# A change to a kernel

A Trainium2 kernel in raw Bass. Each change is traced through the code before it is run; then its result is given, and at the end why.

## The inputs

From the reference program:

~~~python
kernel_name = 'mk_xattn_ffn_d1_seqx_r8_15c625'
~~~

The reference program's inputs, by name, type and shape:

~~~text
x: float32 [64, 128, 128]
ctx_1024: float32 [64, 120, 128]
mask_BxS2_bf0: bool [64, 120]
L0_xattn_wq: float32 [128, 128]
L0_xattn_bq: float32 [128]
L0_xattn_wk: float32 [128, 128]
L0_xattn_bk: float32 [128]
L0_xattn_wv: float32 [128, 128]
L0_xattn_bv: float32 [128]
L0_xattn_wo: float32 [128, 128]
L0_xattn_bo: float32 [128]
L0_ffn_gate_w: float32 [128, 8]
L0_ffn_bias: float32 [8]
L0_ffn_up_w: float32 [8, 128, 512]
L0_ffn_up_b: float32 [8, 512]
L0_ffn_down_w: float32 [8, 512, 128]
L0_ffn_down_b: float32 [8, 128]
L0_ffn_sw_up: float32 [128, 512]
L0_ffn_sb_up: float32 [512]
L0_ffn_sw_down: float32 [512, 128]
L0_ffn_sb_down: float32 [128]
~~~

## The kernel

This version passes the check below. Parts that the changes do not touch are left out, as marked.

~~~python
from contextlib import ExitStack
import numpy as np
import concourse.bass as bass
from concourse import mybir
F32 = mybir.dt.float32
F32R = mybir.dt.float32r
BF16 = mybir.dt.bfloat16
U8 = mybir.dt.uint8
I32 = mybir.dt.int32
ALU = mybir.AluOpType
ACT = mybir.ActivationFunctionType
AX = mybir.AxisListType
NB, LQ, LK, D = 64, 128, 120, 128
NE, FF = 8, 512
GB = 4
NG = NB // GB
T = GB * LQ
TK = GB * LK
BIG = float(2.0 ** 100)
EPS = 1e-5
SCALE = float(1.0 / np.sqrt(8.0))
TOK = NB * LQ
NFULL = 2 * TOK // T
NHALF = NE - 1
NT = NFULL + NHALF
ROOMS = [q for h in range(NE) for q in [(h * NFULL // NE + j, False) for j in range(NFULL // NE)] + ([(h, True)] if h < NHALF else [])]
REGION = TOK + T
XROWS = NE * REGION + (NE - 1) * T
RW = 140
R_W, R_F, R_ID, R_PAD = 128, 136, 137, 138
WW = 2064
W_UPL, W_DNH, W_DNL, W_UPB, W_DNB, W_F, W_OH = 512, 1024, 1536, 2048, 2052, 2053, 2056
LATE_BATCH = {
# ... lines 34 to 41 left out
LATE_GROUP = {
# ... lines 43 to 46 left out
LATE_PORTION = {
# ... lines 48 to 52 left out
TILE_FROM = (14.7, 40.06, 45.42, 68.76, 94.58, 231.86, 246.49, 347.29, 351.04, 363.66, 377.84)
PORTIONS = ((0, 2), (2, 4), (4, 6), (6, 8), (8, 10), (10, 12), (12, 14), (14, 15), (15, 16))
NPOR = len(PORTIONS)
PORTION_OF = [p for p, (a, z) in enumerate(PORTIONS) for _ in range(a, z)]
PB = 4 * max(z - a for a, z in PORTIONS)
NRB = 4
EARLY = len(TILE_FROM) - 1
TILES = ([("shared", n) for n in range(EARLY)] + [("routed", r) for r in range(NT)]
# ... lines 61 to 63 left out
PARTS = [GB // 2 if kind == "routed" and ROOMS[r][1] else GB for kind, r in TILES]
RPARTS = PARTS[R0:R0 + NT]
FINS = [ti for ti, (kind, _) in enumerate(TILES) if kind == "shared"]
FIN_FROM, FIN_STEP, FIN_STEP_LAST = 20.0, 3.6, 2.6
NX, NP, RG, NWT, NXT, NWS, NYO, NF, NFX = 5, 8, 5, 4, 3, 7, 3, 10, 15
NFS = 5
C_ID, C_TRIL, C_PRIO, C_MJ, C_SEL, C_EPS = 0, 128, 256, 264, 268, 272
NV = 2 * NE + 1
C_BASE, C_TAU, C_TAV, C_SUB, C_EO, C_REG, C_TOK, C_PAD, C_N = 274, 282, 322, 362, 402, 420, 438, 502, 506
KB = LK // 4
HW = 9
HEAD_AT = (0, 23, 46, 96)
RANK, SCAN = 18, 5
def constants():
# ... lines 78 to 89 left out
    c[:, C_EO:C_EO + NV] = 128 * np.append(np.tile(np.arange(NE), 2), NE - 1)
    c[:, C_REG:C_REG + NV] = REGION * np.append(np.tile(np.arange(NE), 2), NE)
# ... lines 92 to 94 left out
def mask_constants():
    c = np.zeros((4, 32, 4, 128), np.float32)
    key = KB * np.arange(4)[None, :, None] + np.arange(KB)[:, None, None]
    c[:, 0:KB] = np.where(key > np.arange(128), -BIG, 0.0)
    c[:, KB] = 1.0
    one = np.zeros((4, 32, 32), np.float32)
    one[:, 0:KB, 0:KB] = np.eye(KB)
    return c.reshape(128, 512), one.reshape(128, 32)
def stage_order():
    plan = []
    end = 448.0
    def us(time, stage, n, i=0):
        plan.append((time, len(plan), stage, n, i))
    def at(slot, stage, n, i=0):
        us(7.0 * slot, stage, n, i)
    for slot, stage in ((-9, "km"), (-7.1, "zeros"), (-6.4, "masks"), (-6.3, "ids"), (-3.15, "zeros2"), (-3.1, "vis"), (-3.0, "bo")):
# ... lines 111 to 181 left out
        for (stage, i), time in zip((("er", 0), ("route", 0), ("route", 1), ("rank", 0), ("place", 0), ("route", 2)), times):
# ... lines 183 to 187 left out
    def quarter(x):
        if x < 4 * EARLY:
            ti = max(int(x // 4), 0)
            return end + TILE_FROM[ti] + (x / 4 - ti) * (TILE_FROM[ti + 1] - TILE_FROM[ti])
        ti = min(int(x // 4), len(TILES))
        rows = sum(PARTS[EARLY:ti]) + (x / 4 - ti) * (PARTS[ti] if ti < len(TILES) else GB)
        return end + TILE_FROM[EARLY] + 1.6 * rows
    for ti, (kind, n) in enumerate(TILES):
        def on(k, stage, i=0, ti=ti):
            us(quarter(4 * ti + k), stage, ti, i)
# ... lines 198 to 215 left out
    for f, ti in enumerate(FINS):
        time = done[-1] + (FIN_STEP if done[-1] < last else FIN_STEP_LAST) if f else quarter(4 * LATE0) + FIN_FROM
        time = max(time, quarter(4 * ti + 9.0))
        done.append(time)
        load = done[f - NF] + .2 if f >= NF else quarter(4 * LATE0 + 9) + .01 * f
        plan.append((done[f - NFX] + .55 if f >= NFX else quarter(4 * LATE0) - 90 + 7 * f, len(plan), "f_x", f, 0))
        plan.append((load, len(plan), "f_load", f, 0))
        plan.append((time - 2.2, len(plan), "fsum", f, 0))
        plan.append((time - .4, len(plan), "sum", f, 0))
        plan.append((time, len(plan), "fin", f, 0))
        plan.append((time + .5, len(plan), "out", f, 0))
    return [(s, n, i) for _, _, s, n, i in sorted(plan)]
EMPTIES = {"xT": ("xTs", 1), "k": ("k", 1), "q": ("q", 1), "V": ("V", 1), "A": ("max", 4), "nmT": ("nmTs", 1),
           "B": ("exp", 4), "PV": ("us", 1), "tz": ("norm", 1), "tO": ("oTs", 1), "wo": ("x1", 1), "x2T": ("x2Ts", 1), "router": ("router", 1),
           "rank": ("place", 1), "up": ("gelu", 1), "down": ("ye", 1), "t_xT": ("t_xs", 1), "yT": ("yo", 1), "sum": ("fin", 1), "bo": ("bo", 1), "vis": ("vis", 1)}
def bank_table(order):
    scores, others, table = [(i, None) for i in range(5)], [(i, None) for i in range(5, 8)], {}
    freed_by = {v: k for k, (v, _) in EMPTIES.items()}
    tiles = False
    def pool(stage):
        return scores if tiles or stage in ("A", "B") else others
    for stage, n, i in order:
# ... lines 238 to 240 left out
        if stage in EMPTIES and not (stage == "down" and i):
            table[stage, n, i] = [pool(stage).pop(0) for _ in range(EMPTIES[stage][1])]
        if stage in freed_by:
# ... lines 244 to 249 left out
def xattn_moe_kernel(nc, x, ctxT, mask, maskT, wqT, wkT, wvT, woT, bqT, bkT, bvT, bo, gate_w, gbias,
                     up_w, down_w, wtail, sw_up, sb_upT, sw_down, sb_downT, consts, causal, unit, out):
    m_dram = nc.dram_tensor("m_scratch", (NB, LK), BF16, kind="Internal").ap()
    x1_dram = nc.dram_tensor("x1_scratch", (TOK, D), F32, kind="Internal").ap()
    xs_dram = nc.dram_tensor("xs_scratch", (XROWS, RW), F32, kind="Internal").ap()
    y_dram = nc.dram_tensor("y_scratch", (2 * TOK + NT * T, D), F32, kind="Internal").ap()
    w_dram = nc.dram_tensor("w_scratch", (NE * 128, WW), F32, kind="Internal").ap()
    order = stage_order()
    bank_of = bank_table(order)
    def fin_group(f):
        return TILES[FINS[f]][1]
    with ExitStack() as ctx:
        def sb(name, shape, dt=F32):
            return ctx.enter_context(nc.sbuf_tensor(name, shape, dt))
        def sem(name):
            return ctx.enter_context(nc.semaphore(name))
        def f(ap):
            return ap.bitcast(F32)
        banks = [ctx.enter_context(nc.psum_tensor(f"bank{i}", [128, 512], F32)) for i in range(8)]
# ... lines 269 to 348 left out
        shb = sb("shb", [128, 8])
        stg_ = [x2t[:, 12, :], x2t[:, 13, :]]
        wrow = x2t[:, 8:12, :].rearrange("p a b -> p (a b)")
        wtmp = sb("wtmp", [128, 4, NE])
        ws_ = [sb(f"ws{i}", [128, 4]) for i in range(NWS)]
        ti_ = [sb(f"ti{i}", [128, 4], I32) for i in range(NWS)]
        second = sb("second", [128, 4])
        place = sb("place", [128, 4])
        am = sb("am", [128, 4])
        ar = sb("ar", [128, 4])
        gf_ = [sb(f"gf{i}", [128, T]) for i in range(2)]
        ye_ = [sb(f"ye{i}", [128, T]) for i in range(2)]
        xh_ = [sb(f"xh{i}", [128, T], F32R) for i in range(2)]
        xl_ = [sb(f"xl{i}", [128, T], F32R) for i in range(2)]
        gh_ = [sb(f"gh{i}", [128, T], F32R) for i in range(RG)]
        gl_ = [sb(f"gl{i}", [128, T], F32R) for i in range(3)]
        with ExitStack() as attention:
            def asb(name, shape, dt=F32):
                return attention.enter_context(nc.sbuf_tensor(name, shape, dt))
# ... lines 368 to 373 left out
            kT_ = [asb(f"kT{i}", [128, TK]) for i in range(3)]
        def room(name, floats, used):
            if floats > used:
                sb(name, [128, floats - used])
        ge = kblk_[0][0:1, :, :, :].rearrange("p b j k -> p (b j k)")[:, 0:NT * (NV + 1)].rearrange("p (t e) -> p t e", t=NT)
        ohe = kblk_[1][0:1, :, :, :].rearrange("p b j k -> p (b j k)")[:, 0:NT * NV].rearrange("p (t e) -> p t e", t=NT)
        pre = qblk_[0][0:1, :, :, :].rearrange("p b j k -> p (b j k)")[:, 0:NT * NV].rearrange("p (t e) -> p t e", t=NT)
        xt_ = [sb(f"xt{i}", [128, 4, RW]) for i in range(NXT)]
        wt_ = [sb("wt0", [128, WW], F32R)]
        fx_ = [sb(f"fx{i}", [128, GB, 128]) for i in range(NFX - 7)]
        room("room_k", 2 * 16 * (LK + LQ), NXT * 4 * RW + WW + (NFX - 7) * T)
        yo_ = [sb(f"yo{i}", [128, 4, 128]) for i in range(NYO)]
        fa_ = [sb(f"fa{i}", [128, GB, 128]) for i in range(NF - 8)]
        fb_ = [sb(f"fb{i}", [128, GB, 128]) for i in range(NF - 8)]
        room("room_v", 2 * 16 * 128, (NYO + 2 * NF - 16) * T)
        fx_ += [sb(f"fx{i}", [128, GB, 128]) for i in range(NFX - 7, NFX - 4)]
        fs_ = [sb(f"fs{i}", [128, GB, 128]) for i in range(NFS)]
        room("room_p", NP * 512, (NFS + 3) * T)
        wt_ += [sb(f"wt{1 + i}", [128, WW], F32R) for i in range(2)]
        room("room_r", NRB * PB * RW, 2 * WW)
        wt_.append(sb("wt3", [128, WW], F32R))
        room("room_x", NX * T, WW)
        fa_ = [f(wt_[i // 2][:, 1024 * (i % 2):1024 * (i % 2) + T]).rearrange("p (b h) -> p b h", b=GB) for i in range(8)] + fa_
        fb_ = [f(wt_[i // 2][:, 1024 * (i % 2) + T:1024 * (i % 2) + 2 * T]).rearrange("p (b h) -> p b h", b=GB) for i in range(8)] + fb_
        fx_ += [qT_[i][:, :].rearrange("p (b h) -> p b h", b=GB) for i in range(2)]
        fx_ += [xT[:, :].rearrange("p (b h) -> p b h", b=GB), xhat]
        gl_ += [sb(f"gl{i}", [128, T], F32R) for i in range(3, RG)]
        d_con, d_cau, d_qk, d_small, d_vis, d_km8, d_km, d_sh, d_wtl, d_trash = map(
            sem, ("d_con", "d_cau", "d_qk", "d_small", "d_vis", "d_km8", "d_km", "d_sh", "d_wtl", "d_trash"))
        d_x = [sem(f"d_x{i}") for i in range(NX)]
        d_cx = [sem(f"d_cx{i}") for i in range(2)]
# ... lines 405 to 407 left out
        d_qb = [sem(f"d_qb{i}") for i in range(2)]
        d_stg, d_wst, d_pad = map(sem, ("d_stg", "d_wst", "d_pad"))
        d_y = [sem(f"d_y{i}") for i in range(NYO)]
        d_sc = [sem(f"d_sc{i}") for i in range(NRB)]
        d_t = [sem(f"d_t{i}") for i in range(NXT)]
        d_wt = [sem(f"d_wt{i}") for i in range(NWT)]
        d_f = [sem(f"d_f{i}") for i in range(NF)]
        d_fx, d_fx2 = sem("d_fx"), sem("d_fx2")
        d_out, d_out0 = sem("d_out"), sem("d_out0")
        p_set, p_vz, p_kb, p_qb, p_rs1, p_rs2, p_xb, p_cut, p_wl, p_fs = map(
            sem, ("p_set", "p_vz", "p_kb", "p_qb", "p_rs1", "p_rs2", "p_xb", "p_cut", "p_wl", "p_fs"))
        v_set, v_msk, v_id, v_bob, v_km, v_vis, v_poi = map(sem, ("v_set", "v_msk", "v_id", "v_bob", "v_km", "v_vis", "v_poi"))
        v_st1, v_ag1, v_ve1, v_nb1, v_st2, v_ag2, v_ve2, v_nb2 = map(
            sem, ("v_st1", "v_ag1", "v_ve1", "v_nb1", "v_st2", "v_ag2", "v_ve2", "v_nb2"))
        v_mx, v_nh, v_nm, v_nT, v_rc, v_on, v_x1, v_z = map(
            sem, ("v_mx", "v_nh", "v_nm", "v_nT", "v_rc", "v_on", "v_x1", "v_z"))
        v_top, v_pos, v_idx, v_pad, v_bar, v_tab = map(sem, ("v_top", "v_pos", "v_idx", "v_pad", "v_bar", "v_tab"))
        v_xl, v_id2, v_wm, v_ws, v_lo, v_ye, v_yo, v_fin = map(
            sem, ("v_xl", "v_id2", "v_wm", "v_ws", "v_lo", "v_ye", "v_yo", "v_fin"))
        a_id, a_xh1, a_xT, a_K, a_Q, a_V, a_ex, a_U, a_oc, a_oT, a_xh2, a_x2T, a_er, a_wh, a_xh, a_ge, a_hi = map(
            sem, ("a_id", "a_xh1", "a_xT", "a_K", "a_Q", "a_V", "a_ex", "a_U", "a_oc", "a_oT", "a_xh2", "a_x2T", "a_er", "a_wh", "a_xh", "a_ge", "a_hi"))
        m_vis, m_bo, m_xT, m_K, m_Q, m_V, m_A, m_nT, m_B, m_PV, m_tz, m_tO, m_wo, m_x2T, m_rt, m_rk = map(
            sem, ("m_vis", "m_bo", "m_xT", "m_K", "m_Q", "m_V", "m_A", "m_nT", "m_B", "m_PV", "m_tz", "m_tO", "m_wo", "m_x2T", "m_rt", "m_rk"))
        m_tx, m_up, m_dn, m_yT, m_fs = map(sem, ("m_tx", "m_up", "m_dn", "m_yT", "m_fs"))
        def scattered(p):
            return 16 * sum(2 * GB * (z - a) for q, (a, z) in enumerate(PORTIONS) if q < p and q % NRB == p % NRB)
        def sent(r):
            return 16 * sum(RPARTS[r % NYO:r + 1:NYO])
        block = ctx.enter_context(nc.Block())
        @block.sync
        def _(e):
            def load_x(n):
                e.dma_start(x_[n % NX][:, :, :], x[GB * n:GB * n + GB].rearrange("b q d -> q b d")).then_inc(d_x[n % NX], 16)
            def load_m(n):
                for g in range(4):
                    e.dma_start(mrow_[n % 2][32 * g + KB:32 * g + KB + 1, :, :, :],
                                m_dram[GB * n:GB * n + GB].rearrange("b (c k) -> b c k", c=4).unsqueeze(0)).then_inc(d_m[n % 2], 16)
            def load_ctx(n):
                e.dma_start(cx_[n % 2][:, :], ctxT[:, TK * n:TK * n + TK]).then_inc(d_cx[n % 2], 16)
# ... lines 447 to 465 left out
            def set_up():
                load_m(1)
                e.dma_start(shb[:, 0:4], sb_upT).then_inc(d_sh, 16)
                e.dma_start(shb[:, 4:5], sb_downT).then_inc(d_sh, 16)
                e.dma_start(w_dram[:, W_UPB:WW], wtail).then_inc(d_wtl, 16)
                e.wait_ge(v_set, 1)
                for r in range(NE - 1):
                    e.dma_start(xs_dram[NE * REGION + T * r:NE * REGION + T * r + T].rearrange("(p c) w -> p c w", c=4),
                                padc[:, :, :]).then_inc(d_trash, 16)
            for stage, n, i in order:
# ... lines 476 to 522 left out
                elif stage == "t_load":
# ... lines 524 to 535 left out
                    N = PARTS[n]
                    e.dma_start(xt_[r % NXT][:, 0:N, :],
                                xs_dram[bass.ds(row, LQ * N)].rearrange("(p c) w -> p c w", c=N)).then_inc(d_t[r % NXT], 16)
                elif stage == "t_loadw":
                    r = TILES[n][1]
                    if r == 0:
                        e.wait_ge(d_wst, 16 * NE)
                        e.wait_ge(d_wtl, 16)
                        e.wait_ge(a_xh2, GB * NG)
                        for q in range(NX):
                            e.wait_ge(d_x1[q], 16 * ((NG - 1 - q) // NX + 1))
                    if r >= NWT:
                        e.wait_ge(v_ye, n - NWT + 1)
                    row = e.value_load(tab[0:1, NT + r:NT + r + 1], min_val=0, max_val=128 * (NE - 1))
                    e.dma_start(f(wt_[r % NWT][:, :]), w_dram[bass.ds(row, 128)]).then_inc(d_wt[r % NWT], 16)
                elif stage == "f_x":
                    ff, g = n, fin_group(n)
                    if ff == 0:
# ... lines 554 to 556 left out
                        for r in range(NX):
                            e.wait_ge(d_x1[r], 16 * ((NG - 1 - r) // NX + 1))
                    rows = x1_dram[T * g:T * g + T].rearrange("(b q) d -> q b d", b=GB)
                    if ff < NFX:
                        e.dma_start(fx_[ff][:, :, :], rows).then_inc(d_fx, 16)
                    else:
                        e.wait_ge(d_out0, 16 * (NG - NFX))
                        e.dma_start(fx_[ff - NFX][:, :, :], rows).then_inc(d_fx2, 16)
                elif stage == "f_load":
                    ff, g = n, fin_group(n)
                    if ff == 0:
                        for q in range(NYO):
                            e.wait_ge(d_y[q], sent(NT - 1 - (NT - 1 - q) % NYO))
                    if ff == 0:
                        e.wait_ge(v_ye, R0 + NT)
                    if ff >= NF:
                        e.wait_ge(p_fs, ff - NF + 1)
                    for c, dst in enumerate((fa_, fb_)):
                        e.dma_start(dst[ff % NF][:, :, :], y_dram[TOK * c + T * g:TOK * c + T * g + T]
                                    .rearrange("(b q) d -> q b d", b=GB)).then_inc(d_f[ff % NF], 16)
                elif stage == "out":
                    ff, g = n, fin_group(n)
                    e.wait_ge(v_fin, 7 * (ff + 1))
                    e.dma_start(out[GB * g:GB * g + GB].rearrange("b q d -> q b d"), fx_[ff % NFX][:, :, :]).then_inc(d_out0 if ff < NG - NFX else d_out, 16)
            e.wait_ge(d_out0, 16 * (NG - NFX))
            e.wait_ge(d_out, 16 * NFX)
        @block.scalar
        def _(e):
            e.wait_ge(d_con, 16)
            e.activation(identb[:, :], ident, ACT.Copy).then_inc(a_id, 1)
            for stage, n, i in order:
                k = 4 * n + i
                if stage == "w_split":
# ... lines 590 to 592 left out
                    e.wait_ge(d_stg, 32 * (n + 1))
                    e.activation(hi[:, 0:FF], stg_[0], ACT.Copy).then_inc(a_wh, 1)
                    e.activation(hi[:, W_DNH:W_DNH + FF], stg_[1], ACT.Copy).then_inc(a_wh, 1)
                elif stage == "xhat":
                    e.wait_ge(v_nb1, n + 1)
                    e.wait_ge(m_xT, n)
                    for b in range(GB):
                        e.activation(xhat[:, b, :], x_[n % NX][:, b, :], ACT.Identity, scale=rstd_[n % 2][:, b:b + 1],
                                     bias=nb_[n % 2][:, b:b + 1]).then_inc(a_xh1, 1)
                elif stage == "xTs":
                    bk = banks[bank_of["xT", n, 0][0][0]]
                    e.wait_ge(m_xT, n + 1)
                    e.wait_ge(m_Q, n)
                    e.activation(xT[:, :], bk[:, :], ACT.Copy).then_inc(a_xT, 1)
                elif stage == "k":
                    bk = banks[bank_of["k", n, 0][0][0]]
                    if n == 0:
                        e.wait_ge(d_qk, 64)
                    e.wait_ge(m_K, n + 1)
                    e.wait_ge(m_B, 16 * max(n - 2, 0))
                    e.activation(kT_[n % 3][:, :], bk[:, 0:TK], ACT.Identity, bias=bqk[:, 1:2]).then_inc(a_K, 1)
                elif stage == "q":
                    bk = banks[bank_of["q", n, 0][0][0]]
                    e.wait_ge(m_Q, n + 1)
                    e.wait_ge(m_A, 16 * max(n - 1, 0))
                    if n > 1:
                        e.wait_ge(d_qb[n % 2], 64 * (n // 2))
                    e.activation(qT_[n % 2][:, :], bk[:, :], ACT.Identity, bias=bqk[:, 0:1]).then_inc(a_Q, 1)
                elif stage == "V":
                    bk = banks[bank_of["V", n, 0][0][0]]
                    e.wait_ge(m_V, n + 1)
                    e.wait_ge(p_vz, 4)
                    e.wait_ge(m_PV, 4 * max(n - 1, 0))
                    e.activation(vm_[n % 2][0:LK, :, :, :].rearrange("p b g (j s) -> p (b g j) s", s=32)[:, :, 0:8],
                                 bk[0:LK, :].rearrange("p (h d) -> p h d", d=8), ACT.Copy).then_inc(a_V, 1)
                elif stage == "us":
                    t = GB * n + i
# ... lines 630 to 642 left out
                elif stage == "exp":
                    t = GB * n + i // 2
                    for g in (2 * (i % 2), 2 * (i % 2) + 1):
# ... lines 646 to 652 left out
                        e.activation(prob[u % NP][0:LK, :], banks[bi][0:LK, :], ACT.Exp, scale=sc[0:LK, 0:1],
                                     bias=padb[0:LK, t:t + 1]).then_inc(a_ex, 1)
                elif stage == "xh2":
                    p = PORTION_OF[n]
# ... lines 657 to 660 left out
                    for b in range(GB):
                        e.activation(x2r_[p % NRB][:, a + b, 0:128], x_[n % NX][:, b, :], ACT.Identity, scale=rstd2_[n % 2][:, b:b + 1],
                                     bias=nb2_[n % 2][:, b:b + 1]).then_inc(a_xh2, 1)
                elif stage == "x2Ts":
                    bk = banks[bank_of["x2T", n, 0][0][0]]
                    e.wait_ge(m_x2T, n + 1)
                    if n == 8:
                        e.wait_ge(d_wst, 16 * NE)
                        e.wait_ge(p_wl, 2 * (NE + 1))
                    e.activation(x2t[:, n, :], bk[:, :], ACT.Copy).then_inc(a_x2T, 1)
                elif stage == "er":
                    a, z = GB * PORTIONS[n][0], GB * PORTIONS[n][1]
                    e.wait_ge(v_z, PORTIONS[n][1])
                    e.activation(er[:, a:z, :], er[:, a:z, :], ACT.Exp, scale=-1.0).then_inc(a_er, 1)
                elif stage == "t_xs":
                    if n > 1:
# ... lines 677 to 681 left out
                    else:
                        e.wait_ge(a_x2T, r + 1)
                        src = x2t[:, r, :]
                    e.activation(xh_[n % 2][:, 0:LQ * PARTS[n]], src, ACT.Copy).then_inc(a_xh, 1)
                elif stage == "gelu":
                    e.wait_ge(m_up, k + 1)
# ... lines 688 to 692 left out
                    bias = f(wt_[r % NWT][:, W_UPB + i:W_UPB + i + 1]) if kind == "routed" else shb[:, i:i + 1]
                    w = LQ * PARTS[n]
                    e.activation(gf_[k % 2][:, 0:w], banks[bank_of["up", n, i][0][0]][:, 0:w], ACT.Gelu, bias=bias).then_inc(a_ge, 1)
                elif stage == "hi":
                    e.wait_ge(a_ge, k + 1)
                    if k >= RG:
                        e.wait_ge(m_dn, k - RG + 1)
                    w = LQ * PARTS[n]
                    e.activation(gh_[k % RG][:, 0:w], gf_[k % 2][:, 0:w], ACT.Copy).then_inc(a_hi, 1)
        @block.vector
        def _(e):
            def layer_norm_stats(n, src, stats, agg, var, s_st, s_ag, s_ve, s_rs, s_nb):
                e.wait_ge(s_nb, n)
                for b in range(GB):
                    e.bn_stats(stats[:, b, :], src[:, b, :]).then_inc(s_st, 1)
                e.wait_ge(s_st, 4 * (n + 1))
                for b in range(GB):
                    e.bn_aggr(agg[:, b, :], stats[:, b, :]).then_inc(s_ag, 1)
                e.wait_ge(s_ag, 4 * (n + 1))
                e.wait_ge(s_rs, n)
                e.tensor_scalar(var[:, :], agg[:, :, 1], EPS, None, ALU.add).then_inc(s_ve, 1)
            for stage, n, i in order:
                t = GB * n + i
                k = 4 * n + i
                if stage == "max":
                    t = GB * n + i // 2
                    for g in (2 * (i % 2), 2 * (i % 2) + 1):
# ... lines 720 to 722 left out
                        e.tensor_reduce(nm[:, g, i // 2, :], bk[:, 0:480].rearrange("p (j k) -> p j k", j=4),
                                        AX.X, ALU.max, negate=True).then_inc(v_mx, 1)
                elif stage == "km":
                    e.wait_ge(d_km8, 16)
                    e.tensor_scalar(km[:, :], km8[:, :].bitcast(U8), -BIG, None, ALU.mult).then_inc(v_km, 1)
                elif stage == "masks":
                    e.wait_ge(d_cau, 32)
# ... lines 730 to 732 left out
                elif stage == "ids":
                    e.wait_ge(d_con, 16)
                    e.tensor_copy(trilb[:, :], con[:, C_TRIL:C_TRIL + 128]).then_inc(v_id, 1)
                    e.tensor_copy(selb[:, :, :], con[:, C_SEL:C_SEL + 4].unsqueeze(2).to_broadcast([128, GB, LK])).then_inc(v_id, 1)
                    e.wait_ge(p_set, 5)
                    e.tensor_copy(padc[:, :, R_ID], con[:, C_PAD:C_PAD + 4]).then_inc(v_set, 1)
                elif stage == "vis":
                    e.wait_ge(d_vis, 16)
                    e.tensor_scalar(vis[0:LK, :], visu[0:LK, :], -1.0, 1.0, ALU.mult, ALU.add).then_inc(v_vis, 1)
                    bk = banks[bank_of["vis", 0, 0][0][0]]
                    e.wait_ge(m_vis, 1)
                    e.tensor_reduce(pt_[:, 0:1], bk[:, 64:128], AX.X, ALU.add).then_inc(v_poi, 1)
                    e.tensor_scalar(pz[:, :], bk[:, 0:64], 0.0, 3e38, ALU.is_equal, ALU.mult).then_inc(v_poi, 1)
                    e.wait_ge(v_poi, 2)
                    e.tensor_scalar(pt_[:, 1:2], pt_[:, 0:1], 0.0, None, ALU.is_gt).then_inc(v_poi, 1)
                    e.wait_ge(v_poi, 3)
                    e.tensor_scalar(pt_[:, 0:1], pt_[:, 1:2], -1.0, 1.0, ALU.mult, ALU.add).then_inc(v_poi, 1)
                    e.tensor_scalar(sc[:, :], pt_[:, 1:2], SCALE, None, ALU.mult).then_inc(v_poi, 1)
                    e.tensor_scalar(poison, pz[:, :], pt_[:, 1:2], 10.0, ALU.mult, ALU.mult).then_inc(v_poi, 1)
# ... lines 752 to 810 left out
                elif stage == "route":
                    a, z = GB * PORTIONS[n][0], GB * PORTIONS[n][1]
                    N = z - a
                    r0 = RANK * n
                    def bc(v):
                        return v[:, 0:N].unsqueeze(2).to_broadcast([128, N, NE])
                    prio = con[:, C_PRIO:C_PRIO + 8].unsqueeze(1).to_broadcast([128, N, NE])
                    S1, S2, EQ, M = s1[:, 0:N, :], s2[:, 0:N, :], eq[:, 0:N, :], Mb[:, 0:N, :]
                    def first_of(at, src, m, pm, hot):
                        e.wait_ge(v_top, r0 + at)
                        e.tensor_reduce(m[:, 0:N], src, AX.X, ALU.max).then_inc(v_top, 1)
                        e.wait_ge(v_top, r0 + at + 1)
                        e.tensor_tensor(EQ, src, bc(m), ALU.is_equal).then_inc(v_top, 1)
                        e.wait_ge(v_top, r0 + at + 2)
                        e.tensor_tensor(EQ, EQ, prio, ALU.mult).then_inc(v_top, 1)
                        e.wait_ge(v_top, r0 + at + 3)
                        e.tensor_reduce(pm[:, 0:N], EQ, AX.X, ALU.max).then_inc(v_top, 1)
                        e.wait_ge(v_top, r0 + at + 4)
                        e.tensor_tensor(oh[:, hot, 0:N, :], EQ, bc(pm), ALU.is_equal).then_inc(v_top, 1)
# ... lines 830 to 860 left out
                elif stage == "place":
                    a, z = GB * PORTIONS[n][0], GB * PORTIONS[n][1]
                    N = z - a
# ... lines 864 to 939 left out
                elif stage == "t_w":
# ... lines 941 to 944 left out
                    N = PARTS[n]
                    rows = xt_[r % NXT][:, 0:N, :]
                    e.tensor_tensor(wtmp[:, 0:N, :], rows[:, :, R_W:R_W + 8],
                                    f(wt_[r % NWT][:, W_OH:W_OH + 8]).unsqueeze(1).to_broadcast([128, N, NE]), ALU.mult).then_inc(v_wm, 1)
                    e.tensor_scalar(second[:, 0:N], rows[:, :, R_F], f(wt_[r % NWT][:, W_F:W_F + 1]), float(TOK),
                                    ALU.not_equal, ALU.mult).then_inc(v_wm, 1)
                    e.scalar_tensor_tensor(out=place[:, 0:N], in0=rows[:, :, R_PAD], scalar=float(T * r), in1=rows[:, :, R_ID],
                                           op0=ALU.mult, op1=ALU.add).then_inc(v_wm, 1)
                    e.wait_ge(v_wm, 3 * (r + 1))
                    if r >= NWS:
                        e.wait_ge(v_yo, r - NWS + 1)
                        e.wait_ge(d_y[(r - NWS) % NYO], sent(r - NWS))
                    e.tensor_tensor(ti_[r % NWS][:, 0:N], place[:, 0:N], second[:, 0:N], ALU.add).then_inc(v_id2, 1)
                    e.tensor_reduce(ws_[r % NWS][:, 0:N], wtmp[:, 0:N, :], AX.X, ALU.add).then_inc(v_ws, 1)
                elif stage == "lo":
                    e.wait_ge(a_hi, k + 1)
                    if k == 3:
                        e.wait_ge(m_B, 4 * NB)
# ... lines 963 to 966 left out
                elif stage == "ye":
# ... lines 968 to 970 left out
                    if kind == "routed":
                        if r > 1:
                            e.wait_ge(m_yT, r - 1)
                        w = LQ * PARTS[n]
                        e.tensor_scalar(ye_[r % 2][:, 0:w], bk[:, 0:w], f(wt_[r % NWT][:, W_DNB:W_DNB + 1]), None, ALU.add).then_inc(v_ye, 1)
                    else:
                        e.tensor_scalar(x2t[:, r, :], bk[:, :], shb[:, 4:5], 0.1, ALU.add, ALU.mult).then_inc(v_ye, 1)
                elif stage == "yo":
                    r = TILES[n][1]
                    N = PARTS[n]
                    bk = banks[bank_of["yT", n, 0][0][0]][:, 0:128 * N].rearrange("p (c h) -> p c h", c=N)
                    e.wait_ge(m_yT, r + 1)
                    if r == 0:
                        e.wait_ge(m_PV, NB)
                    if r >= NYO:
                        e.wait_ge(d_y[r % NYO], sent(r - NYO))
                    e.wait_ge(v_ws, r + 1)
                    e.tensor_tensor(yo_[r % NYO][:, 0:N, :], bk, ws_[r % NWS][:, 0:N].unsqueeze(2).to_broadcast([128, N, 128]),
                                    ALU.mult).then_inc(v_yo, 1)
                elif stage == "fin":
                    ff = n
                    bk = banks[bank_of["sum", n, 0][0][0]][:, :].rearrange("p (b h) -> p b h", b=GB)
                    fx = fx_[ff % NFX]
                    e.wait_ge(m_fs, ff + 1)
                    if ff < NFX:
                        e.wait_ge(d_fx, 16 * NFX)
                    else:
                        e.wait_ge(d_fx2, 16 * (NG - NFX))
                    e.wait_ge(v_fin, 7 * ff)
                    e.tensor_reduce(am[:, :], bk, AX.X, ALU.max, apply_absolute_value=True).then_inc(v_fin, 1)
                    e.wait_ge(v_fin, 7 * ff + 1)
                    e.tensor_scalar(am[:, :], am[:, :], 1e-6, None, ALU.add).then_inc(v_fin, 1)
                    e.wait_ge(v_fin, 7 * ff + 2)
                    e.reciprocal(ar[:, :], am[:, :]).then_inc(v_fin, 1)
                    e.wait_ge(v_fin, 7 * ff + 3)
                    for b in range(GB):
                        e.scalar_tensor_tensor(out=fx[:, b, :], in0=bk[:, b, :], scalar=ar[:, b:b + 1], in1=fx[:, b, :],
                                               op0=ALU.mult, op1=ALU.add).then_inc(v_fin, 1)
        @block.gpsimd
        def _(e):
            e.memset(onesb[:, :], 1.0).then_inc(p_set, 1)
            e.memset(nhalf[:, :], -0.5).then_inc(p_set, 1)
            e.memset(padc[:, :, :], 0.0).then_inc(p_set, 1)
            e.wait_ge(p_set, 3)
            e.memset(padc[:, :, R_F:R_F + 1], -1.0).then_inc(p_set, 1)
            e.memset(padc[:, :, R_PAD:R_PAD + 1], 1.0).then_inc(p_set, 1)
            e.memset(cA[:, 0:NE], 0.0).then_inc(p_set, 1)
            e.memset(cB[:, 0:NE], 0.0).then_inc(p_set, 1)
            e.memset(cC[:, 0:NE], 0.0).then_inc(p_set, 1)
            e.memset(cum[:, 0:1], 0.0).then_inc(p_set, 1)
            e.memset(cum[:, NV:NV + 1], 1e6).then_inc(p_set, 1)
            e.memset(kblk_[0][:, :, :, :], 0.0).then_inc(p_kb, 1)
            for stage, n, i in order:
                t = GB * n + i
                k = 4 * n + i
                if stage == "w_split":
                    row = wsh if n == NE else wrow.bitcast(F32R)
                    e.wait_ge(a_wh, 2 * n + 1)
                    e.tensor_tensor(row[:, W_UPL:W_UPL + FF], stg_[0], f(row[:, 0:FF]), ALU.subtract).then_inc(p_wl, 1)
                    e.wait_ge(a_wh, 2 * n + 2)
                    e.tensor_tensor(row[:, W_DNL:W_DNL + FF], stg_[1], f(row[:, W_DNH:W_DNH + FF]), ALU.subtract).then_inc(p_wl, 1)
                elif stage in ("zeros", "zeros2"):
                    q = int(stage == "zeros2")
                    if q == 0:
                        e.wait_ge(v_msk, 3)
                        e.wait_ge(v_id, 2)
                    else:
                        e.memset(kblk_[1][:, :, :, :], 0.0).then_inc(p_kb, 1)
                    e.memset(qblk_[q][:, :, :, :], 0.0).then_inc(p_qb, 1)
                    e.memset(vm_[q][:, :, :, :], 0.0).then_inc(p_vz, 1)
                    e.wait_ge(p_vz, 2 * q + 1)
                    e.memset(vm_[q][:, :, :, :].rearrange("p b g (j s) -> p (b g j) s", s=32)[:, :, 8:9], 1.0).then_inc(p_vz, 1)
                    for q in range(NRB if q else 0):
                        e.memset(x2r_[q][:, :, R_W:RW], 0.0).then_inc(p_set, 1)
                elif stage == "rs1":
                    e.wait_ge(v_ve1, n + 1)
                    if n > 1:
                        e.wait_ge(a_xh1, 4 * (n - 1))
                    e.tensor_tensor(rstd_[n % 2][:, :], ve[:, :], nhalf[:, :], ALU.pow).then_inc(p_rs1, 1)
                elif stage == "xb":
                    e.wait_ge(a_xh1, 4 * (n + 1))
                    e.wait_ge(v_bob, 1)
                    e.tensor_tensor(x_[n % NX][:, :, :], x_[n % NX][:, :, :], bob[:, :].unsqueeze(1).to_broadcast([128, GB, 128]),
                                    ALU.add).then_inc(p_xb, 1)
                elif stage == "B":
                    for g in range(4):
                        u = 4 * t + g
                        pv = prob[u % NP][0:LK, :].rearrange("p (j q) -> p j q", j=4)
                        e.wait_ge(a_ex, u + 1)
                        e.affine_select(out=pv, in_=pv, compare_op=ALU.is_ge, fill=0.0, base=0, pattern=[[0, 4], [1, 128]],
                                        channel_multiplier=-1).then_inc(p_cut, 1)
                elif stage == "rs2":
                    e.wait_ge(v_ve2, n + 1)
                    if n > 1:
                        e.wait_ge(a_xh2, 4 * (n - 1))
                    e.tensor_tensor(rstd2_[n % 2][:, :], ve2[:, :], nhalf[:, :], ALU.pow).then_inc(p_rs2, 1)
                elif stage == "scatter":
                    rows, idx = x2r_[n % NRB], idx_[n % NRB]
                    if i == 0:
                        e.wait_ge(v_pos, SCAN * (n + 1))
                        e.wait_ge(v_top, RANK * (n + 1))
                        e.wait_ge(v_idx, 2 * (n + 1))
                        e.wait_ge(a_xh2, GB * PORTIONS[n][1])
                    for c in range(2):
                        e.indirect_dma_start(xs_dram, bass.IndirectOffsetOnAxis(ap=idx[:, c, i:i + 1], axis=0), rows[:, i, :],
                                             None).then_inc(d_sc[n % NRB], 16)
                elif stage == "send":
                    r = TILES[n][1]
                    e.wait_ge(v_yo, r + 1)
                    e.wait_ge(v_id2, r + 1)
                    for c in range(PARTS[n]):
                        e.indirect_dma_start(y_dram, bass.IndirectOffsetOnAxis(ap=ti_[r % NWS][:, c:c + 1], axis=0),
                                             yo_[r % NYO][:, c, :], None).then_inc(d_y[r % NYO], 16)
                elif stage == "fsum":
                    e.wait_ge(d_f[n % NF], 32 * (n // NF + 1))
                    e.wait_ge(m_fs, max(n - NFS + 1, 0))
                    e.tensor_tensor(fs_[n % NFS][:, :, :], fa_[n % NF][:, :, :], fb_[n % NF][:, :, :], ALU.add).then_inc(p_fs, 1)
        @block.tensor
        def _(e):
            def emptied(had):
                if had is None:
                    return
                stage, n, i, g = had
                t = GB * n + i
                if stage == "vis":
                    e.wait_ge(v_poi, 2)
                elif stage == "bo":
                    e.wait_ge(v_bob, 1)
                elif stage == "xT":
                    e.wait_ge(a_xT, n + 1)
                elif stage == "k":
                    e.wait_ge(a_K, n + 1)
                elif stage == "q":
                    e.wait_ge(a_Q, n + 1)
                elif stage == "V":
                    e.wait_ge(a_V, n + 1)
                elif stage == "A":
                    e.wait_ge(v_mx, 4 * t + g + 1)
                elif stage == "nmT":
                    e.wait_ge(v_nT, n + 1)
                elif stage == "B":
                    e.wait_ge(a_ex, 4 * t + g + 1)
                elif stage == "PV":
                    e.wait_ge(a_U, t + 1)
                elif stage == "tz":
                    e.wait_ge(v_on, t + 1)
                elif stage == "tO":
                    e.wait_ge(a_oT, t + 1)
                elif stage == "wo":
                    e.wait_ge(v_x1, t + 1)
                elif stage == "x2T":
                    e.wait_ge(a_x2T, n + 1)
                elif stage == "router":
                    e.wait_ge(v_z, n + 1)
                elif stage == "rank":
                    e.wait_ge(v_pos, SCAN * n + 2)
                elif stage == "up":
                    e.wait_ge(a_ge, 4 * n + i + 1)
                elif stage == "down":
                    e.wait_ge(v_ye, n + 1)
                elif stage == "t_xT":
                    e.wait_ge(v_xl, n + 1)
                elif stage == "yT":
                    e.wait_ge(v_yo, TILES[n][1] + 1)
                elif stage == "sum":
                    e.wait_ge(v_fin, 7 * (n + 1))
            def take(stage, n, i):
                (b, had), = bank_of[stage, n, i]
                emptied(had)
                return banks[b]
            e.wait_ge(d_con, 16)
            for stage, n, i in order:
                t = GB * n + i
                k = 4 * n + i
                if stage == "vis":
                    bk = take(stage, n, i)
                    e.wait_ge(v_vis, 1)
                    e.wait_ge(v_id, 1)
                    e.wait_ge(p_set, 1)
                    e.matmul(bk[:, 0:64], trilb[0:LK, :], vis[0:LK, :], start=True, stop=True)
                    e.matmul(bk[:, 64:128], onesb[0:LK, :], vis[0:LK, :], start=True, stop=True, skip_group_check=True).then_inc(m_vis, 1)
# ... lines 1152 to 1155 left out
                elif stage == "xT":
                    bk = take(stage, n, i)
                    e.wait_ge(a_xh1, 4 * (n + 1))
                    for b in range(GB):
                        ins = e.transpose(bk[:, 128 * b:128 * b + 128], xhat[:, b, :], ident)
                    ins.then_inc(m_xT, 1)
                elif stage == "k":
                    bk = take(stage, n, i)
# ... lines 1164 to 1167 left out
                elif stage == "q":
                    bk = take(stage, n, i)
                    e.wait_ge(a_xT, n + 1)
                    e.matmul(bk[:, :], wq[:, :], xT[:, :], start=True, stop=True).then_inc(m_Q, 1)
                elif stage == "V":
                    bk = take(stage, n, i)
                    e.wait_ge(d_cx[n % 2], 16 * (n // 2 + 1))
                    for b in range(GB):
                        ins = e.matmul(bk[0:LK, 128 * b:128 * b + 128], cx_[n % 2][:, LK * b:LK * b + LK], wv[:, :],
                                       start=True, stop=True, skip_group_check=True)
                    ins.then_inc(m_V, 1)
                elif stage == "A":
                    if t == 0:
# ... lines 1181 to 1258 left out
                elif stage == "rank":
                    bk = take(stage, n, i)
                    N = GB * (PORTIONS[n][1] - PORTIONS[n][0])
                    M = Mb[:, 0:N, :].rearrange("p b e -> p (b e)")
# ... lines 1263 to 1317 left out
def kernel(**inputs):
    import concourse.bacc as bacc
    from concourse.bass_utils import run_bass_kernel_spmd
    def a(name):
        return np.asarray(inputs[name])
    def c(v):
        return np.ascontiguousarray(v)
# ... lines 1325 to 1359 left out
    for name, v in arrays.items():
        feeds[f"in_{name}"] = v
        args.append(nc.dram_tensor(f"in_{name}", v.shape, mybir.dt.from_np(v.dtype), kind="ExternalInput").ap())
    args.append(nc.dram_tensor("out_0", (NB, LQ, D), F32, kind="ExternalOutput").ap())
# ... lines 1364 to 1367 left out
~~~

## The check

Each version is built for the chip and then run in the instruction-level simulator with its race detector on. The run must end, and the outputs must be finite and agree with the reference within bounds. A version can fail by a data race, a semaphore race, a deadlock, NaN or inf, wrong values, a read of memory that it has not written, or a refusal by the build. The simulator fills memory that was never written with NaN and refuses most reads of bytes that still belong to an earlier tile.

## Change 1, to the kernel above

~~~diff
--- before.py
+++ after.py
@@ -223,6 +223,8 @@
         plan.append((time - 2.2, len(plan), "fsum", f, 0))
         plan.append((time - .4, len(plan), "sum", f, 0))
         plan.append((time, len(plan), "fin", f, 0))
+        plan.append((time + .2, len(plan), "fmul", f, 0))
+        plan.append((time + .4, len(plan), "fadd", f, 0))
         plan.append((time + .5, len(plan), "out", f, 0))
     return [(s, n, i) for _, _, s, n, i in sorted(plan)]
 EMPTIES = {"xT": ("xTs", 1), "k": ("k", 1), "q": ("q", 1), "V": ("V", 1), "A": ("max", 4), "nmT": ("nmTs", 1),
@@ -355,7 +357,7 @@
         second = sb("second", [128, 4])
         place = sb("place", [128, 4])
         am = sb("am", [128, 4])
-        ar = sb("ar", [128, 4])
+        ar_ = [sb(f"ar{i}", [128, 4]) for i in range(2)]
         gf_ = [sb(f"gf{i}", [128, T]) for i in range(2)]
         ye_ = [sb(f"ye{i}", [128, T]) for i in range(2)]
         xh_ = [sb(f"xh{i}", [128, T], F32R) for i in range(2)]
@@ -385,14 +387,16 @@
         yo_ = [sb(f"yo{i}", [128, 4, 128]) for i in range(NYO)]
         fa_ = [sb(f"fa{i}", [128, GB, 128]) for i in range(NF - 8)]
         fb_ = [sb(f"fb{i}", [128, GB, 128]) for i in range(NF - 8)]
-        room("room_v", 2 * 16 * 128, (NYO + 2 * NF - 16) * T)
+        fm_ = [sb("fm0", [128, GB - 1, 128])]
+        room("room_v", 2 * 16 * 128, (NYO + 2 * NF - 16) * T + (GB - 1) * 128)
         fx_ += [sb(f"fx{i}", [128, GB, 128]) for i in range(NFX - 7, NFX - 4)]
         fs_ = [sb(f"fs{i}", [128, GB, 128]) for i in range(NFS)]
         room("room_p", NP * 512, (NFS + 3) * T)
         wt_ += [sb(f"wt{1 + i}", [128, WW], F32R) for i in range(2)]
         room("room_r", NRB * PB * RW, 2 * WW)
         wt_.append(sb("wt3", [128, WW], F32R))
-        room("room_x", NX * T, WW)
+        fm_.append(sb("fm1", [128, GB - 1, 128]))
+        room("room_x", NX * T, WW + (GB - 1) * 128)
         fa_ = [f(wt_[i // 2][:, 1024 * (i % 2):1024 * (i % 2) + T]).rearrange("p (b h) -> p b h", b=GB) for i in range(8)] + fa_
         fb_ = [f(wt_[i // 2][:, 1024 * (i % 2) + T:1024 * (i % 2) + 2 * T]).rearrange("p (b h) -> p b h", b=GB) for i in range(8)] + fb_
         fx_ += [qT_[i][:, :].rearrange("p (b h) -> p b h", b=GB) for i in range(2)]
@@ -414,8 +418,8 @@
         d_f = [sem(f"d_f{i}") for i in range(NF)]
         d_fx, d_fx2 = sem("d_fx"), sem("d_fx2")
         d_out, d_out0 = sem("d_out"), sem("d_out0")
-        p_set, p_vz, p_kb, p_qb, p_rs1, p_rs2, p_xb, p_cut, p_wl, p_fs = map(
-            sem, ("p_set", "p_vz", "p_kb", "p_qb", "p_rs1", "p_rs2", "p_xb", "p_cut", "p_wl", "p_fs"))
+        p_set, p_vz, p_kb, p_qb, p_rs1, p_rs2, p_xb, p_cut, p_wl, p_fs, p_fin = map(
+            sem, ("p_set", "p_vz", "p_kb", "p_qb", "p_rs1", "p_rs2", "p_xb", "p_cut", "p_wl", "p_fs", "p_fin"))
         v_set, v_msk, v_id, v_bob, v_km, v_vis, v_poi = map(sem, ("v_set", "v_msk", "v_id", "v_bob", "v_km", "v_vis", "v_poi"))
         v_st1, v_ag1, v_ve1, v_nb1, v_st2, v_ag2, v_ve2, v_nb2 = map(
             sem, ("v_st1", "v_ag1", "v_ve1", "v_nb1", "v_st2", "v_ag2", "v_ve2", "v_nb2"))
@@ -424,8 +428,8 @@
         v_top, v_pos, v_idx, v_pad, v_bar, v_tab = map(sem, ("v_top", "v_pos", "v_idx", "v_pad", "v_bar", "v_tab"))
         v_xl, v_id2, v_wm, v_ws, v_lo, v_ye, v_yo, v_fin = map(
             sem, ("v_xl", "v_id2", "v_wm", "v_ws", "v_lo", "v_ye", "v_yo", "v_fin"))
-        a_id, a_xh1, a_xT, a_K, a_Q, a_V, a_ex, a_U, a_oc, a_oT, a_xh2, a_x2T, a_er, a_wh, a_xh, a_ge, a_hi = map(
-            sem, ("a_id", "a_xh1", "a_xT", "a_K", "a_Q", "a_V", "a_ex", "a_U", "a_oc", "a_oT", "a_xh2", "a_x2T", "a_er", "a_wh", "a_xh", "a_ge", "a_hi"))
+        a_id, a_xh1, a_xT, a_K, a_Q, a_V, a_ex, a_U, a_oc, a_oT, a_xh2, a_x2T, a_er, a_wh, a_xh, a_ge, a_hi, a_fm = map(
+            sem, ("a_id", "a_xh1", "a_xT", "a_K", "a_Q", "a_V", "a_ex", "a_U", "a_oc", "a_oT", "a_xh2", "a_x2T", "a_er", "a_wh", "a_xh", "a_ge", "a_hi", "a_fm"))
         m_vis, m_bo, m_xT, m_K, m_Q, m_V, m_A, m_nT, m_B, m_PV, m_tz, m_tO, m_wo, m_x2T, m_rt, m_rk = map(
             sem, ("m_vis", "m_bo", "m_xT", "m_K", "m_Q", "m_V", "m_A", "m_nT", "m_B", "m_PV", "m_tz", "m_tO", "m_wo", "m_x2T", "m_rt", "m_rk"))
         m_tx, m_up, m_dn, m_yT, m_fs = map(sem, ("m_tx", "m_up", "m_dn", "m_yT", "m_fs"))
@@ -576,7 +580,8 @@
                                     .rearrange("(b q) d -> q b d", b=GB)).then_inc(d_f[ff % NF], 16)
                 elif stage == "out":
                     ff, g = n, fin_group(n)
-                    e.wait_ge(v_fin, 7 * (ff + 1))
+                    e.wait_ge(v_fin, 4 * (ff + 1))
+                    e.wait_ge(p_fin, ff + 1)
                     e.dma_start(out[GB * g:GB * g + GB].rearrange("b q d -> q b d"), fx_[ff % NFX][:, :, :]).then_inc(d_out0 if ff < NG - NFX else d_out, 16)
             e.wait_ge(d_out0, 16 * (NG - NFX))
             e.wait_ge(d_out, 16 * NFX)
@@ -699,6 +704,14 @@
                         e.wait_ge(m_dn, k - RG + 1)
                     w = LQ * PARTS[n]
                     e.activation(gh_[k % RG][:, 0:w], gf_[k % 2][:, 0:w], ACT.Copy).then_inc(a_hi, 1)
+                elif stage == "fmul":
+                    ff = n
+                    bk = banks[bank_of["sum", n, 0][0][0]][:, :].rearrange("p (b h) -> p b h", b=GB)
+                    e.wait_ge(v_fin, 4 * ff + 3)
+                    e.wait_ge(p_fin, max(ff - 1, 0))
+                    for b in range(1, GB):
+                        ins = e.activation(fm_[ff % 2][:, b - 1, :], bk[:, b, :], ACT.Identity, scale=ar_[ff % 2][:, b:b + 1])
+                    ins.then_inc(a_fm, 1)
         @block.vector
         def _(e):
             def layer_norm_stats(n, src, stats, agg, var, s_st, s_ag, s_ve, s_rs, s_nb):
@@ -996,16 +1009,16 @@
                         e.wait_ge(d_fx, 16 * NFX)
                     else:
                         e.wait_ge(d_fx2, 16 * (NG - NFX))
-                    e.wait_ge(v_fin, 7 * ff)
+                    e.wait_ge(v_fin, 4 * ff)
                     e.tensor_reduce(am[:, :], bk, AX.X, ALU.max, apply_absolute_value=True).then_inc(v_fin, 1)
-                    e.wait_ge(v_fin, 7 * ff + 1)
+                    e.wait_ge(v_fin, 4 * ff + 1)
                     e.tensor_scalar(am[:, :], am[:, :], 1e-6, None, ALU.add).then_inc(v_fin, 1)
-                    e.wait_ge(v_fin, 7 * ff + 2)
-                    e.reciprocal(ar[:, :], am[:, :]).then_inc(v_fin, 1)
-                    e.wait_ge(v_fin, 7 * ff + 3)
-                    for b in range(GB):
-                        e.scalar_tensor_tensor(out=fx[:, b, :], in0=bk[:, b, :], scalar=ar[:, b:b + 1], in1=fx[:, b, :],
-                                               op0=ALU.mult, op1=ALU.add).then_inc(v_fin, 1)
+                    e.wait_ge(v_fin, 4 * ff + 2)
+                    e.wait_ge(a_fm, max(ff - 1, 0))
+                    e.reciprocal(ar_[ff % 2][:, :], am[:, :]).then_inc(v_fin, 1)
+                    e.wait_ge(v_fin, 4 * ff + 3)
+                    e.scalar_tensor_tensor(out=fx[:, 0, :], in0=bk[:, 0, :], scalar=ar_[ff % 2][:, 0:1], in1=fx[:, 0, :],
+                                           op0=ALU.mult, op1=ALU.add).then_inc(v_fin, 1)
         @block.gpsimd
         def _(e):
             e.memset(onesb[:, :], 1.0).then_inc(p_set, 1)
@@ -1035,6 +1048,7 @@
                         e.wait_ge(v_msk, 3)
                         e.wait_ge(v_id, 2)
                     else:
+                        e.wait_ge(v_poi, 8)
                         e.memset(kblk_[1][:, :, :, :], 0.0).then_inc(p_kb, 1)
                     e.memset(qblk_[q][:, :, :, :], 0.0).then_inc(p_qb, 1)
                     e.memset(vm_[q][:, :, :, :], 0.0).then_inc(p_vz, 1)
@@ -1085,6 +1099,15 @@
                     e.wait_ge(d_f[n % NF], 32 * (n // NF + 1))
                     e.wait_ge(m_fs, max(n - NFS + 1, 0))
                     e.tensor_tensor(fs_[n % NFS][:, :, :], fa_[n % NF][:, :, :], fb_[n % NF][:, :, :], ALU.add).then_inc(p_fs, 1)
+                elif stage == "fadd":
+                    ff = n
+                    fx = fx_[ff % NFX]
+                    e.wait_ge(a_fm, ff + 1)
+                    if ff < NFX:
+                        e.wait_ge(d_fx, 16 * NFX)
+                    else:
+                        e.wait_ge(d_fx2, 16 * (NG - NFX))
+                    e.tensor_tensor(fx[:, 1:GB, :], fx[:, 1:GB, :], fm_[ff % 2][:, :, :], ALU.add).then_inc(p_fin, 1)
         @block.tensor
         def _(e):
             def emptied(had):
@@ -1133,7 +1156,8 @@
                 elif stage == "yT":
                     e.wait_ge(v_yo, TILES[n][1] + 1)
                 elif stage == "sum":
-                    e.wait_ge(v_fin, 7 * (n + 1))
+                    e.wait_ge(v_fin, 4 * (n + 1))
+                    e.wait_ge(a_fm, n + 1)
             def take(stage, n, i):
                 (b, had), = bank_of[stage, n, i]
                 emptied(had)
~~~

### Trace

1. Hunks in order.
 - `stage_order`: adds stages `fmul` at `time + .2` and `fadd` at `time + .4`.
 - `ar` becomes `ar_[0..1]`, each [128, 4].
 - `fm_[0]`, [128, 3, 128], goes before `room_v`. `fm_[1]` goes before `room_x`. Both room sums grow by 384 floats.
 - New semaphores are `p_fin` and `a_fm`.
 - Sync `out`: the `v_fin` threshold becomes 4 per group, plus a `p_fin` wait.
 - Scalar gains `fmul`: three activations from the `sum` bank into `fm_`.
 - Vector `fin` keeps only block 0 of the four multiply-adds.
 - GpSimd `zeros2` gains `e.wait_ge(v_poi, 8)`.
 - GpSimd gains `fadd`, which updates `fx[:, 1:GB, :]`.
 - Tensor `emptied("sum")` waits for `v_fin` and `a_fm`.

2. Space. `room_v` covers 2*16*128 = 4096 floats, and the use is (3+20-16)*512 + 384 = 3968, so a 128-float filler remains. `room_x` covers 5*512 = 2560 floats, and the use is 2064 + 384 = 2448, which leaves 112. Neither region overflows into its neighbour. `ar_` adds 16 bytes per partition. The total cannot be formed because lines 269 to 348 are left out, but the growth is small. The two added semaphores make roughly 150 from the printed lists, under the 256 on the core, of which some are reserved.

3. Who last used the bytes of `fm_[0]`? They are floats 3584 to 3967 of the old V region, inside the second `vm_` buffer if the regions follow the room names. The last reader is the tensor engine's PV stage. Scalar writes `fm_[0]` after `e.wait_ge(v_fin, 4 * ff + 3)`, and vector reached that value after `m_fs >= 1` and after `yo` with `e.wait_ge(m_PV, NB)`. The chain orders the reuse.

4. Who last used the bytes of `fm_[1]`? They are floats 2064 to 2447 of the x region, inside `x_[4]`. Its last reads include the `x1_dram` store and the `xh2` activations. The `f_x` loads are issued after the waits on every `d_x1[r]`, and `fin` waits for `d_fx` at 16*15 = 240 before it raises `v_fin`. Scalar's own `xh2` reads are covered too: sync's `t_loadw` for r = 0 waits for `a_xh2` at `GB * NG` before those loads. This reuse is ordered as well.

5. `v_fin` count. Each `fin` does reduce (+1), add (+1), reciprocal (+1) and one multiply-add (+1), hence 4. For ff = 0 the waits are 0, 1, 2, 3, and the end is 4. For ff = 7 they are 28, 29, 30, 31, and the end is 32. For ff = 15 they are 60 to 63, and the end is 64. `out` waits for 4*(ff+1). No printed threshold of 7 remains.

6. `ar_` reuse. At ff = 2 the reciprocal writes `ar_[0]`, last read by `fmul` 0 and by the multiply-add of `fin` 0. `e.wait_ge(a_fm, max(ff - 1, 0))` asks for 1, and `fmul` 0 raises `a_fm` to 1 on its last activation. Scalar's queue is strict FIFO, so the earlier activations are ahead of it. The multiply-add of `fin` 0 is covered by `v_fin >= 8`. At ff = 15 the wait is 14, which means `fmul` 13, the previous user of slot 1. Correct.

7. `fm_` reuse. At ff = 2 `fmul` waits for `p_fin >= 1`, which is `fadd` 0 complete. At ff = 15 it waits for 14, `fadd` 13. `fadd` reads after `a_fm >= ff + 1`. `out` waits for `v_fin` at 4*(ff+1) and for `p_fin >= ff + 1`, so both halves of `fx` are complete. Vector writes block 0 and GpSimd writes blocks 1 to 3, which are disjoint bytes. The reload for ff = 15 into `fx_[0]` waits for `d_out0 >= 16`, the output of group 0.

8. Operands. `fadd` touches only SBUF, so GpSimd does not reach PSUM. The activation takes a [128, 1] SBUF scale, computes `scale * in` and writes fp32 to SBUF. The values match the removed multiply-add up to rounding.

9. Cycles among the new waits. `fmul` ff needs the reciprocal of `fin` ff, which needs `a_fm >= ff - 1`, an older `fmul`. With a step of 2.6, `fsum` f+1 lies at about `time + .4`, a tie with `fadd` f, so either can come first on GpSimd. Does that matter? `fsum` f+1 needs loads and `m_fs >= f - 3`, never `p_fin` of f, so no cycle forms. A bank freed at `fin` can be taken before `fmul` in plan order. Tensor then waits for `a_fm`, and scalar's `fmul` depends on vector only. Part of `bank_table` is left out, so the exact next holder cannot be named.

10. `e.wait_ge(v_poi, 8)`. Printed increments of `v_poi` are the reduce, `pz`, `pt_[:, 1:2]`, `pt_[:, 0:1]`, `sc` and `poison`: six. Lines 752 to 810 follow inside or after the `vis` branch and are left out. They may supply two more, and a hang cannot be asserted from them. `zeros2` at -3.15 precedes `vis` at -3.1. The tensor side of `vis` needs `v_vis`, `v_id` and `p_set >= 1`, which do not depend on `zeros2`. No printed cycle exists.

11. Accesses to the `sum` bank. The bank is one [128, 512] fp32 tensor, 2 KiB per partition, so blocks 0 to 3 share one bank and all four quadrants. Before the change only vector read it. Now vector does `e.wait_ge(v_fin, 4 * ff + 3)` and then reads `bk[:, 0, :]`. Scalar does `e.wait_ge(v_fin, 4 * ff + 3)` and then reads `bk[:, b, :]` for b = 1, 2, 3. For ff = 0 both are released by the same increment to 3, the reciprocal's. Scalar's other wait is `p_fin >= 0`, which holds.

12. Does anything separate those reads? Scalar does not wait for `v_fin = 4*ff + 4`, and vector does not wait for `a_fm = ff + 1` before its multiply-add. Its `a_fm` wait concerns an older group only. At ff = 7 both are released at 31, and at ff = 15 at 63. Disjoint columns do not help: the Trainium skill's PSUM page says a ScalarE read and a VectorE read of the same bank and quadrant at once raise `PSUM_COLLISION`, disjoint columns included, and colliding reads mostly return wrong data. It asks for guards by bank and quadrant.

13. The tensor side of that bank is safe: the next writer waits for both `v_fin >= 4 * (n + 1)` and `a_fm >= n + 1`. The conflict is only between the two readers, and it recurs in all 16 groups.

14. Weighing. The counters, the slot reuse and the space close. The unseen total of `v_poi` stays open and would be met earlier if it fell short, but nothing printed shows that. The followed fault is the unordered same-bank access of scalar and vector. What remains uncertain is whether the detector counts two reads as a bank conflict. The forecast is a PSUM bank conflict in `fin` against `fmul`.

Verdict before the run: it fails with a data race (chance of passing: 42 in 100).

### Result

The version failed with a data race.

~~~text
PsumBankConflict: PSUM bank conflict (core 0): Activation READ(bank7) and the earlier DVE READ(bank7) both use PSUM bank 7, partitions 0-31, and nothing orders them: the earlier instruction is DVE instruction #1649 and engine Activation is only synchronized with DVE instructions through #1648.
Prior Instruction I-9420 : DVE TensorScalarPtr wait:S[v_fin]>=3 out=[dt.float32@fx0_set:[[512, 128], [1, 128]]] in=[dt.float32@bank7_set:[[512, 128], [1, 128]], dt.float32@ar0_set:[[4, 128], [1, 1]], dt.float32@fx0_set:[[512, 128], [1, 128]]] op0=AluOpType.mult reverse0=False op1=AluOpType.add reverse1=False apply_transpose=False is_tensor_scalar_addr=False is_scalar_tensor_tensor=True is_tensor_tensor_scan=False negate_second_output=False  update:S[v_fin]++1
Current Instruction I-5195 : ACT Activation wait:S[p_fin]>=0 out=[dt.float32@fm0_set:[[384, 128], [1, 128]]] in=[dt.float32@bank7_set+128:[[512, 128], [1, 128]], 0, dt.float32@ar0_set+1:[[4, 128], [1, 1]], 0] func=ActivationFunctionType.Identity 
~~~

## Trying a fix

Steps 11 and 12 found this: DVE TensorScalarPtr I-9420 and Activation I-5195 are the `fin` and `fmul` reads of bank 7 for group 0. The count 3 reached through #1648 leaves #1649 unordered. `fmul` must also count that multiply-add.

~~~diff
--- before.py
+++ after.py
@@ -708,5 +708,5 @@
                     ff = n
                     bk = banks[bank_of["sum", n, 0][0][0]][:, :].rearrange("p (b h) -> p b h", b=GB)
-                    e.wait_ge(v_fin, 4 * ff + 3)
+                    e.wait_ge(v_fin, 4 * ff + 4)
                     e.wait_ge(p_fin, max(ff - 1, 0))
                     for b in range(1, GB):
~~~

At `4 * ff + 4` the multiply-add of `fin` has ended before any `fmul` read of the bank, and the next tensor write still waits for `a_fm`. The next reduce waits for the same count, so no increment races and no cycle forms: `fin` needs only `fmul` of `ff - 2`. Space is unchanged. The open risks are the unseen total behind `v_poi >= 8` and a reuse hidden by this fault; both look small. Chance of passing: 85 in 100.

The patched version passed the check.

The run confirms that `4 * ff + 4` closes the bank fault and that `v_poi >= 8` can be met; no chip ran it. It is a cure, giving up the overlap of vector's multiply-add with scalar's reads of the same group. "`fin` needs only `fmul` of `ff - 2`" is false: `fin` also waits for `m_fs` and the `fx` loads, and `m_fs` needs the bank's former holder emptied. No cycle results.

## Why change 1 failed

The rule is in the Trainium skill's PSUM page: two engines may not use one bank and quadrant at once, two reads included, and waits have to order them by bank and quadrant.

A chip would be harmed too, whenever the reads overlap (not run): that page measured `PSUM_COLLISION` and mostly wrong data for ScalarE and VectorE reads. The original kernel was safe here because vector alone read the `sum` bank.

The trace in hindsight. The forecast before the first run was right, by the right cause, which steps 11 and 12 found. One clause of step 9 is false: "scalar's `fmul` depends on vector only" overlooks `e.wait_ge(p_fin, max(ff - 1, 0))`, a wait on GpSimd that step 7 itself uses. That wait asks only for `fadd` of group ff - 2 or older, so step 9's conclusion that no cycle forms still stands. One count is loose: step 2's "roughly 150 from the printed lists" comes to 137 printed semaphores, still under the 256 on the core, of which some are reserved, with the few on left-out lines. Step 14's doubt whether the detector counts two reads is settled: it does. Step 10 rested on left-out lines. It counted six printed `v_poi` increments against the wait for 8; the patched version keeps that wait and ends, so it can be met. Step 9 also rested partly on the left-out part of `bank_table`; no cycle appeared in the patched version.

To carry over. When two of TensorE, ScalarE and VectorE use one PSUM bank and quadrant, check that a wait orders their accesses, even if both only read and their columns are disjoint. Two waits for the same semaphore value put no order between the accesses that follow them on the two engines.
